# A change to a kernel

A Trainium2 kernel in raw Bass. Each change is traced through the code before it is run; then its result is given, and at the end why.

## The inputs

The reference program's inputs, by name, type and shape:

~~~text
L0_attn_x: float32 [32, 256, 128]
L0_attn_ln_w: float32 [128]
L0_attn_ln_b: float32 [128]
L0_attn_wq: float32 [16, 128, 8]
L0_attn_wk: float32 [16, 128, 8]
L0_attn_wv: float32 [16, 128, 8]
L0_attn_wo: float32 [128, 128]
L0_ffn_W: float32 [128, 128]
L0_ffn_b: float32 [128]
L0_ffn_lora_down: float32 [4, 100]
L0_ffn_lora_up: float32 [50, 4]
L0_ffn_down_aux: float32 [100, 128]
L0_ffn_up_aux: float32 [128, 50]
~~~

## The kernel

This version passes the check below. Parts that the changes do not touch are left out, as marked.

~~~python
from contextlib import ExitStack
import concourse.bass as bass
from concourse import mybir
F32 = mybir.dt.float32
BF16 = mybir.dt.bfloat16
ALU = mybir.AluOpType
ACT = mybir.ActivationFunctionType
AX = mybir.AxisListType
P = 128
BATCHES, SEQ, D = 32, 256, 128
HEADS = 16
HD = D // HEADS
NB = SEQ // P
# ... lines 14 to 17 left out
SCORE_ROWS = SPLIT_ROWS + MAX_PARTS
GROUP = 4
GROUPS = HEADS // GROUP
HALF = HEADS // 2
HALVES = HEADS // HALF
VW = P // GROUP
SUB = VW // 2
VBLOCK = VW + SUB
# ... lines 26 to 28 left out
RING = 4
STEP_FROM, LOOP_FROM, LOOP_TO, STEP_TO = 2, 8, 28, 29
RANK, DDIM, UDIM = 4, 100, 50
# ... lines 32 to 46 left out
def head(slot):
    return slot // HALF * HALF + 2 * (slot % GROUP) + slot % HALF // GROUP
# ... lines 49 to 51 left out
        self.static = isinstance(base, int)
    def runs(self, offset):
        return not self.static or 0 <= self.base + self.u + offset < BATCHES
# ... lines 55 to 60 left out
    def done(self, offset, per=1, extra=0):
        c = self.u + offset + 1
        if self.static:
            return per * min(max(0, self.base + c), BATCHES + extra)
        if (c, per) not in self.cache:
            self.cache[c, per] = self.eng.snap((self.base + c) * per if per > 1 else self.base + c)
        return self.cache[c, per]
# ... lines 68 to 71 left out
    for it in range(STEP_FROM, LOOP_FROM):
# ... lines 73 to 77 left out
    for it in range(LOOP_TO, STEP_TO):
        step(Iteration(eng, it, 0, {}))
    last(Iteration(eng, 0, 0, {}))
def build(nc, x, ln_w, ln_b, wq, wk, wv, wo, w_t, bias, down_t, up_t, down_aux, up_aux_t, out):
    with ExitStack() as ctx:
# ... lines 83 to 88 left out
        def bank(name):
            return ctx.enter_context(nc.psum_tensor(name, [P, 512], F32))
        max_bank = [bank(f"max_bank{i}") for i in range(2)]
        score_bank = [bank(f"score_bank{i}") for i in range(SCORE_BANKS)]
        pv_bank = bank("pv_bank")
        bank6 = bank("bank6")
        bank7 = bank("bank7")
# ... lines 96 to 122 left out
        v_ext = [sb(f"v_ext{i}", [P, NB, HEADS, VBLOCK]) for i in range(RING)]
# ... lines 124 to 130 left out
        pv_s = [sb(f"pv_s{i}", [P, SEQ]) for i in range(HALVES)]
# ... lines 132 to 158 left out
        s_v, s_vx = sem("v_in_bank6"), sem("v_ext_ready")
# ... lines 160 to 165 left out
        s_pv, s_pvs = sems("pv_in_bank_group", GROUPS), sems("pv_copied_half", HALVES)
# ... lines 167 to 200 left out
        def _(sp):
# ... lines 202 to 230 left out
            def expand(it, o):
# ... lines 232 to 241 left out
                for half in range(HALVES):
                    heads = slice(half * HALF, half * HALF + HALF)
                    if half == 0:
# ... lines 245 to 247 left out
                    for turn in range(PARTS):
                        a, n = turn * PART_ROWS, PART_ROWS + (MAX_PARTS if turn == PARTS - 1 else 0)
                        sp.dma_start(qx[r][a:a + n, heads, :], q[0:n, heads, :]).then_inc(s_expand[half], 16)
                    if half == 0:
                        sp.wait_ge(s_stored, it.done(o, STORES))
                    for turn in range(PARTS):
                        a = turn * PART_ROWS
                        sp.dma_start(kx[r][a:a + PART_ROWS, heads, :],
                                     k[turn * HD:turn * HD + PART_ROWS, heads, :]).then_inc(s_expand[half], 16)
# ... lines 257 to 260 left out
            def expand_first_queries(half):
                if half == 0:
# ... lines 263 to 265 left out
                heads = slice(half * HALF, half * HALF + HALF)
                q = q_rows[0].rearrange("(r h) s -> r h s", h=HEADS)
                for turn in range(PARTS):
                    a, n = turn * PART_ROWS, PART_ROWS + (MAX_PARTS if turn == PARTS - 1 else 0)
                    sp.dma_start(qx[0][a:a + n, heads, :], q[0:n, heads, :]).then_inc(s_expand[half], 16)
# ... lines 271 to 349 left out
        def _(pool):
# ... lines 351 to 377 left out
            def fill_v(slot):
                pool.memset(v_ext[slot][:, :, :, :], 0.0).then_inc(s_vfill, 1)
                pool.wait_ge(s_vfill, 2 * slot + 1)
                pool.memset(v_ext[slot][:, :, :, SUB + HD:SUB + HD + 1], 1.0).then_inc(s_vfill, 1)
# ... lines 382 to 395 left out
            def normalize(to, source, p, first, signal):
                for n in range(NB):
                    ins = pool.tensor_scalar(to[:, n, :], source[:, n, :], mv[p][:, first + n, 0:1],
                                             rs[p][:, first + n:first + n + 1], ALU.subtract, ALU.mult)
                ins.then_inc(signal, 1)
# ... lines 401 to 421 left out
            def mask(it, o, group):
                pool.wait_ge(s_exp[GROUP * group + GROUP - 1], it.done(o))
                if not it.static:
                    alone(pool, "pool")
                t = probs[:, GROUP * group:GROUP * group + GROUP, :].rearrange("p h (c s) -> p (h c) s", s=SEQ)[:, :, 0:P]
                pool.affine_select(out=t, in_=t, compare_op=ALU.is_ge, fill=0.0, base=0,
                                   pattern=[[0, GROUP * NB], [1, P]], channel_multiplier=-1)\
                    .then_inc(s_mask[group], 1)
# ... lines 430 to 459 left out
                rstd(at, 4)
                mask(at, 0, 0)
                mask(at, 0, 1)
                split_maxima(at, 1)
                normalize_x(at, 4)
                third_parts(at, 3)
                mask(at, 0, 2)
                mask(at, 0, 3)
                rstd(at, 5)
                mask(at, 1, 0)
                normalize_x(at, 5)
                split_maxima(at, 2)
                third_parts(at, 4)
                mask(at, 1, 1)
                mask(at, 1, 2)
            def step(it):
                if it.runs(-1):
                    mask(it, -1, 3)
                if it.runs(0):
                    mask(it, 0, 0)
                    mask(it, 0, 1)
                if it.runs(1):
                    split_maxima(it, 1)
                if it.runs(3):
                    third_parts(it, 3)
                if norms(it, 4):
                    rstd(it, 4)
                if it.runs(4):
                    normalize_x(it, 4)
                if it.runs(0):
                    mask(it, 0, 2)
            def last(at):
                mask(at, 29, 0)
                mask(at, 28, 3)
                split_maxima(at, 30)
                mask(at, 29, 1)
                rstd(at, 33)
                mask(at, 29, 2)
                mask(at, 29, 3)
                mask(at, 30, 0)
                mask(at, 30, 1)
                split_maxima(at, 31)
                rstd(at, 34)
                mask(at, 30, 2)
                mask(at, 30, 3)
                mask(at, 31, 0)
                rstd(at, 35)
                mask(at, 31, 1)
                mask(at, 31, 2)
                mask_last_heads(HEADS - GROUP, GROUP - 1)
                mask_last_heads(HEADS - 1, 1)
                last_rstd(1, 29, True)
                last_rstd(2, 30, False)
                last_rstd(3, 30, True)
                last_rstd(4, 31, False)
                last_rstd(5, 31, True)
            iterate(pool, first, step, last)
        @block.scalar
        def _(act):
            def exp(it, o, h):
                act.wait_ge(s_score[h], it.done(o))
                if h % GROUP == 0 and (it.static or h in (8,)):
                    act.wait_ge(s_pv[h // GROUP], it.done(o - 1))
                act.activation(probs[:, h, 0:PW], score_bank[SCORE_BANK[h]][:, 0:PW], ACT.Exp, scale=SCALE / Q_SCALE)\
                    .then_inc(s_exp[h], 1)
            def copy_maxT(it, o):
                act.wait_ge(s_mTp, it.done(o))
                if it.static:
# ... lines 528 to 538 stand in the diff
                act.wait_ge(s_stored, it.done(o - 1, STORES))
                act.activation(parts[:, 0, :, :], bank6[:, :].rearrange("p (a s) -> p a s", a=2), ACT.Copy)\
                    .then_inc(s_p1, 1)
            def second_parts(it, o):
                act.wait_ge(s_rest, it.done(o))
                act.activation(parts[:, 1, :, :], rest[:, :, :], ACT.Copy).then_inc(s_p2, 1)
            def first_parts_half(which):
                act.wait_ge((s_q0, s_qk)[which], 1)
                act.activation(parts[:, 0, which, :], (score_bank[0], bank6)[which][:, 0:SEQ], ACT.Copy)\
                    .then_inc((s_p1q, s_p1)[which], 1)
            def second_parts_half(which):
                act.wait_ge((s_restq, s_rest)[which], 1)
                act.activation(parts[:, 1, which, :], rest[:, which, :], ACT.Copy).then_inc((s_p2q, s_p2)[which], 1)
            def store_first_keys():
                act.wait_ge(s_p3, 1)
                for first, n in ((0, PARTS), (PARTS, PARTS - 1)):
                    act.dma_start(k_rows[0][first * P:(first + n) * P, :].rearrange("(i p) s -> p i s", p=P),
                                  parts[:, 0:n, 1, :]).then_inc(s_stored, 16)
            def expand_first_keys(half):
                if half == 0:
                    act.wait_ge(s_slot[0], 2)
                    act.wait_ge(s_stored, STORES)
                heads = slice(half * HALF, half * HALF + HALF)
                k = k_rows[0].rearrange("(r h) s -> r h s", h=HEADS)
                for turn in range(PARTS - (half == 0)):
                    a = turn * PART_ROWS
                    act.dma_start(kx[0][a:a + PART_ROWS, heads, :], k[turn * HD:turn * HD + PART_ROWS, heads, :])\
                        .then_inc(s_expand[half], 16)
            def fill_queries(slot):
                act.wait_ge(s_mask_made, N_MASKS)
                act.activation(qx[slot][64:P, :, :].rearrange("p h (n s) -> p (h n) s", s=P),
                               mask_q[64:P, :].rearrange("p (o s) -> p o s", o=1).to_broadcast([64, HEADS * NB, P]),
                               ACT.Copy).then_inc(s_slot[slot], 1)
            def fill_keys(slot):
                act.wait_ge(s_mask_made, N_MASKS)
                act.activation(kx[slot][64:P, :, :].rearrange("p h (n s) -> p (h n) s", s=P),
                               mask_k[64:P, :].rearrange("p (o s) -> p o s", o=1).to_broadcast([64, HEADS * NB, P]),
                               ACT.Copy).then_inc(s_slot[slot], 1)
            def copy_v(it, o):
                act.wait_ge(s_v, it.done(o))
                if it.static:
                    act.wait_ge(s_vfill, 2 * min(RING, it.base + o + 1))
                    act.wait_ge(s_pv[GROUPS - 1], it.done(o - RING))
                act.activation(v_ext[it.ring(o)][:, :, :, SUB:SUB + HD],
                               bank7[:, 0:SEQ].rearrange("p (n h e) -> p n h e", n=NB, h=HEADS), ACT.Copy)\
                    .then_inc(s_vx, 1)
            def scale_yT(it, o):
                act.wait_ge(s_xT, it.done(o))
                if it.static:
                    act.wait_ge(s_w1, N_W1)
                    act.wait_ge(s_v, it.done(o - 1))
                act.activation(yT[:, :], bank6[:, 0:SEQ], ACT.Identity, bias=lnb_s[:, :], scale=lnw_s[:, :])\
                    .then_inc(s_yT, 1)
            def copy_attnT(it, o):
                act.wait_ge(s_aT, it.done(o))
                if it.static:
                    act.wait_ge(s_wo, it.done(o - 1))
                act.activation(attnT[:, :], bank7[:, 0:SEQ], ACT.Copy).then_inc(s_aTs, 1)
            def copy_zT(it, o):
                act.wait_ge(s_zT, it.done(o))
                if it.static:
                    act.wait_ge(s_ff, it.done(o - 1))
                act.activation(zT[:, :], bank6[:, 0:SEQ], ACT.Copy).then_inc(s_zTs, 1)
            def normalize_f(it, o, *made):
                act.wait_ge(*(made or (s_rs, turns(it, o - F_AT))))
                act.wait_ge(s_st, it.done(o - 2, 16))
                r = rs[it.parity(o - F_AT)]
                for n in range(NB):
                    ins = act.activation(y[it.parity(o)][:, n, :], f[it.parity(o)][:, n, :], ACT.Copy,
                                         scale=r[:, 2 * NB + n:2 * NB + n + 1])
                ins.then_inc(s_y, 1)
            def first(at):
# ... lines 611 to 617 left out
                copy_v(at, 0)
                expand_first_keys(0)
                expand_first_keys(1)
                first_parts(at, 1)
                second_parts(at, 1)
                copy_v(at, 1)
                scale_yT(at, 2)
                fill_keys(2)
                fill_queries(2)
                first_parts(at, 2)
                second_parts(at, 2)
                copy_v(at, 2)
                copy_maxT(at, 0)
                scale_yT(at, 3)
                exp(at, 0, 0)
                exp(at, 0, 1)
                exp(at, 0, 2)
                exp(at, 0, 3)
                exp(at, 0, 4)
                first_parts(at, 3)
                exp(at, 0, 5)
                exp(at, 0, 6)
                exp(at, 0, 7)
                exp(at, 0, 8)
                exp(at, 0, 9)
                exp(at, 0, 10)
                exp(at, 0, 11)
                copy_maxT(at, 1)
                copy_v(at, 3)
                second_parts(at, 3)
                exp(at, 0, 12)
                exp(at, 0, 13)
                copy_pv(at, 0, 0)
                exp(at, 0, 14)
                scale_yT(at, 4)
                exp(at, 0, 15)
                exp(at, 1, 0)
                exp(at, 1, 1)
                exp(at, 1, 2)
                exp(at, 1, 3)
                exp(at, 1, 4)
                exp(at, 1, 5)
                first_parts(at, 4)
                exp(at, 1, 6)
                exp(at, 1, 7)
                exp(at, 1, 8)
                copy_pv(at, 0, 1)
                second_parts(at, 4)
                exp(at, 1, 9)
                exp(at, 1, 10)
                copy_v(at, 4)
                copy_maxT(at, 2)
                exp(at, 1, 11)
                exp(at, 1, 12)
                exp(at, 1, 13)
                scale_yT(at, 5)
                exp(at, 1, 14)
                copy_pv(at, 1, 0)
                exp(at, 1, 15)
                exp(at, 2, 0)
                copy_attnT(at, 0)
                exp(at, 2, 1)
                exp(at, 2, 2)
                exp(at, 2, 3)
                copy_zT(at, 0)
                exp(at, 2, 4)
                exp(at, 2, 5)
                exp(at, 2, 6)
                exp(at, 2, 7)
                first_parts(at, 5)
                exp(at, 2, 8)
                second_parts(at, 5)
                copy_v(at, 5)
                copy_pv(at, 1, 1)
                copy_maxT(at, 3)
                exp(at, 2, 9)
                exp(at, 2, 10)
            def step(it):
                if it.runs(0):
# ... lines 697 to 703 stand in the diff
                    exp(it, 1, 0)
                if it.runs(-1):
                    copy_attnT(it, -1)
                if it.runs(1):
                    exp(it, 1, 1)
                    exp(it, 1, 2)
                    exp(it, 1, 3)
                if it.runs(4):
                    scale_yT(it, 4)
                if it.runs(1):
                    exp(it, 1, 4)
                    exp(it, 1, 5)
                if it.runs(-1):
                    copy_zT(it, -1)
                if it.runs(1):
                    exp(it, 1, 6)
                    exp(it, 1, 7)
                if it.runs(4):
                    first_parts(it, 4)
                if it.runs(1):
                    exp(it, 1, 8)
                if it.runs(4):
                    second_parts(it, 4)
                if it.runs(0):
                    copy_pv(it, 0, 1)
                if it.runs(4):
                    copy_v(it, 4)
                if it.runs(2):
                    copy_maxT(it, 2)
                if it.runs(1):
                    exp(it, 1, 9)
                if it.runs(-3):
                    normalize_f(it, -3)
                if it.runs(1):
                    exp(it, 1, 10)
            def last(at):
                exp(at, 29, 11)
                copy_attnT(at, 28)
                exp(at, 29, 12)
                exp(at, 29, 13)
                exp(at, 29, 14)
                exp(at, 30, 0)
                exp(at, 29, 15)
                exp(at, 30, 1)
                exp(at, 30, 2)
                exp(at, 30, 3)
                copy_pv(at, 29, 0)
                exp(at, 30, 4)
                exp(at, 30, 5)
                copy_zT(at, 28)
                exp(at, 30, 6)
                exp(at, 30, 7)
                exp(at, 30, 8)
                exp(at, 30, 9)
                exp(at, 30, 10)
                exp(at, 30, 11)
                copy_pv(at, 29, 1)
                copy_maxT(at, 31)
                exp(at, 30, 12)
                exp(at, 30, 13)
                normalize_f(at, 26)
                exp(at, 30, 14)
                exp(at, 30, 15)
                copy_pv(at, 30, 0)
                copy_attnT(at, 29)
                exp(at, 31, 0)
                exp(at, 31, 1)
                exp(at, 31, 2)
                exp(at, 31, 3)
                exp(at, 31, 4)
                normalize_f(at, 27)
                exp(at, 31, 5)
                exp(at, 31, 6)
                exp(at, 31, 7)
                copy_pv(at, 30, 1)
                copy_zT(at, 29)
                exp(at, 31, 8)
                exp(at, 31, 9)
                exp(at, 31, 10)
                exp(at, 31, 11)
                exp(at, 31, 12)
                exp(at, 31, 13)
                exp(at, 31, 14)
                copy_pv(at, 31, 0)
                exp(at, 31, 15)
                copy_pv(at, 31, 1)
                copy_zT(at, 30)
                normalize_f(at, 29, s_lrs, 1)
                copy_attnT(at, 31)
                normalize_f(at, 30, s_lrs, 3)
                copy_zT(at, 31)
            for tile, dram in first_weights:
                act.dma_start(tile[:, :], dram[:, :]).then_inc(s_w1, 16)
            act.wait_ge(s_ones, 1)
            act.activation(warm[:, :], ones_row[:, :], ACT.Exp)
            iterate(act, first, step, last)
        @block.vector
        def _(dve):
# ... lines 802 to 804 left out
            for t in mv:
                ins = dve.memset(t[:, :, :], 1.0)
            ins.then_inc(s_mvinit, 1)
            dve.wait_ge(s_mvinit, 1)
            def low_rank(stage):
                dve.wait_ge(s_low, stage + 1)
                if stage == 0:
                    dve.tensor_copy(bias_t[:, :], pv_bank[:, 0:D])
                    dve.tensor_copy(low1[:, :], pv_bank[0:RANK, D:2 * D]).then_inc(s_lowc, 1)
                elif stage == 1:
                    dve.tensor_copy(low2[:, :], pv_bank[0:UDIM, 0:D]).then_inc(s_lowc, 1)
                elif stage == 2:
                    dve.wait_ge(s_w, N_W)
                    dve.tensor_tensor(wd_s[:, :], pv_bank[:, 0:D], w_raw[:, :], ALU.add).then_inc(s_lowc, 1)
# ... lines 819 to 821 left out
                elif stage == 3:
                    dve.tensor_copy(bias_s[:, :], pv_bank[:, D:2 * D])
                    dve.tensor_copy(wc_s[:, :], pv_bank[:, 0:D]).then_inc(s_lowc, 1)
                else:
                    dve.tensor_copy(wf_s[:, :], pv_bank[:, 0:D]).then_inc(s_lowc, 1)
# ... lines 827 to 839 left out
            def normalize_x(it, o):
# ... lines 841 to 843 left out
                for n in range(NB):
                    ins = dve.tensor_scalar(xhat[:, n, :], xa[it.ring(o)][:, n, :], mv[p][:, n, 0:1], rs[p][:, n:n + 1],
                                            ALU.subtract, ALU.mult)
                ins.then_inc(s_xhat, 1)
            def copy_attnT(it, o):
                dve.wait_ge(s_aT, it.done(o))
                dve.wait_ge(s_wo, it.done(o - 1))
                dve.tensor_copy(attnT[:, :], bank7[:, 0:SEQ]).then_inc(s_aTs, 1)
# ... lines 852 to 855 left out
            def normalize_f(it, o, *made):
# ... lines 857 to 860 left out
                for n in range(NB):
                    ins = dve.tensor_scalar(y[it.parity(o)][:, n, :], f[it.parity(o)][:, n, :], r[:, 2 * NB + n:2 * NB + n + 1], None,
                                            ALU.mult)
                ins.then_inc(s_y, 1)
            def norm_stats(it, o):
                if it.static:
                    dve.wait_ge(s_mv, turns(it, o - 1))
                for k, (offset, loaded, per) in enumerate(((o, s_xa, 16), (o + Z_AT, s_z, 1), (o + F_AT, s_f, 1))):
                    if it.runs(offset):
                        source = (xa[it.ring(offset)], z, f[it.parity(offset)])[k]
                        dve.wait_ge(loaded, it.done(offset, per))
                        for n in range(NB):
                            ins = dve.bn_stats(st[:, k * NB + n, :], source[:, n, :])
                ins.then_inc(s_stat, 1)
            def norm_aggregate(it, o):
# ... lines 876 to 882 left out
                for k, offset in enumerate((o, o + Z_AT, o + F_AT)):
                    if it.runs(offset):
                        for n in range(NB):
                            ins = dve.bn_aggr(mv[it.parity(o)][:, k * NB + n, :], st[:, k * NB + n, :])
                ins.then_inc(s_mv, 1)
            def last_norm(nth, o, of_f):
# ... lines 889 to 895 left out
                for n in range(NB):
                    ins = dve.bn_stats(st[:, k * NB + n, :], source[:, n, :])
                ins.then_inc(s_lstat, 1)
# ... lines 899 to 902 left out
                for n in range(NB):
                    ins = dve.bn_aggr(mv[p][:, k * NB + n, :], st[:, k * NB + n, :])
                ins.then_inc(s_lmv, 1)
# ... lines 906 to 923 left out
            def pvT(bank):
                return bank[:, 0:SEQ].rearrange("p (n c w) -> p n c w", n=NB, c=HALF)
            def reciprocals(it, o, half, bank=bank7):
                dve.wait_ge(s_ot[half], it.done(o))
                dve.reciprocal(rden[half][:, :, :], pvT(bank)[:, :, :, HD]).then_inc(s_rden[half], 1)
            def divide(it, o, half, bank=bank7):
                dve.wait_ge(s_rden[half], it.done(o))
# ... lines 931 to 934 left out
                dve.tensor_tensor(attn[:, :, half * HALF * HD:(half + 1) * HALF * HD].rearrange("p n (c e) -> p n c e", c=HALF),
                                  pvT(bank)[:, :, :, 0:HD],
                                  rden[half][:, :, :].rearrange("p n (c o) -> p n c o", o=1).to_broadcast([P, NB, HALF, HD]),
                                  ALU.mult).then_inc(s_norm[half], 1)
# ... lines 939 to 946 left out
            def residual(it, o):
# ... lines 948 to 951 left out
                dve.scalar_tensor_tensor(out=z[:, :, :], in0=xr[it.parity(o)][:, :, :], scalar=2.0,
                                         in1=bank7[:, 0:SEQ].rearrange("p (n d) -> p n d", n=NB),
                                         op0=ALU.mult, op1=ALU.add).then_inc(s_z, 1)
            def scale_ff(it, o, bank=bank7, made=()):
# ... lines 956 to 962 left out
                for n in range(NB):
                    ins = dve.scalar_tensor_tensor(out=f[it.parity(o)][:, n, :], in0=bank[:, n * D:n * D + D],
                                                   scalar=r[:, NB + n:NB + n + 1], in1=bias_s[:, :],
                                                   op0=ALU.mult, op1=ALU.add)
                ins.then_inc(s_f, 1)
# ... lines 968 to 1130 left out
                last_norm(1, 29, True)
                residual(at, 30)
                reciprocals(at, 31, 0, max_bank[0])
                divide(at, 31, 0, max_bank[0])
                last_norm(2, 30, False)
                reciprocals(at, 31, 1, score_bank[0])
                divide(at, 31, 1, score_bank[0])
                scale_ff(at, 30, max_bank[1], (s_lrs, 2))
                last_norm(3, 30, True)
                residual(at, 31)
                last_norm(4, 31, False)
                scale_ff(at, 31, max_bank[0], (s_lrs, 4))
                last_norm(5, 31, True)
                normalize_f(at, 31, s_lrs, 5)
            iterate(dve, first, step, last)
        @block.tensor
        def _(pe):
            def low_rank(stage):
                if stage == 0:
                    pe.wait_ge(s_ones, 1)
                    pe.wait_ge(s_w, N_W)
                    pe.matmul(pv_bank[:, 0:D], bias_row[:, :], ones_row[:, :], start=True, stop=True)
                    ins = pe.matmul(pv_bank[0:RANK, D:2 * D], down_s[:, :], daux_s[:, :], start=True, stop=True)
                elif stage == 1:
                    pe.wait_ge(s_lowc, 1)
                    ins = pe.matmul(pv_bank[0:UDIM, 0:D], up_s[:, :], low1[:, :], start=True, stop=True)
                elif stage == 2:
                    pe.wait_ge(s_lowc, 2)
                    ins = pe.matmul(pv_bank[:, 0:D], low2[:, :], uaux_s[:, :], start=True, stop=True)
                elif stage == 3:
                    pe.wait_ge(s_lowc, 4)
                    pe.matmul(pv_bank[:, D:2 * D], bias_t[:, :], center[:, :], start=True, stop=True)
                    ins = pe.matmul(pv_bank[:, 0:D], wi_s[:, :], center[:, :], start=True, stop=True)
                else:
                    pe.wait_ge(s_lowc, 5)
                    ins = pe.matmul(pv_bank[:, 0:D], wc_s[:, :], center[:, :], start=True, stop=True)
                ins.then_inc(s_low, 1)
            def bank_free(it, *users):
                for signal, offset in users:
                    if it.runs(offset):
                        pe.wait_ge(signal, it.done(offset))
                        return
            def max_scores(it, o, unit):
                q, k = qx[it.ring(o)], kx[it.ring(o)]
                quad, kind = unit // 3, unit % 3
                if unit % (UNITS // HALVES) == 0:
                    pe.wait_ge(s_expand[unit // (UNITS // HALVES)], it.done(o, EXPAND))
                pe.wait_ge(s_mread[(unit - 2) % UNITS], it.done(o if unit >= 2 else o - 1))
                b = max_bank[unit % 2]
                if kind == 0:
                    for g in range(GROUP):
                        h = quad * GROUP + g
                        ins = pe.matmul(b[:, g * P:g * P + P], q[:, h, 0:P], k[:, h, 0:P], start=True, stop=True)
                else:
                    for g in range(2):
                        h = quad * GROUP + 2 * (kind - 1) + g
                        pe.matmul(b[:, g * SEQ:g * SEQ + P], q[:, h, P:SEQ], k[:, h, P:SEQ], start=True, stop=True)
                        ins = pe.matmul(b[:, g * SEQ + P:g * SEQ + SEQ], q[0:SCORE_ROWS, h, P:SEQ],
                                        k[0:SCORE_ROWS, h, 0:P], start=True, stop=True)
                ins.then_inc(s_mscore[unit], 1)
            def scores(it, o, h):
                q, k, i = qx[it.ring(o)], kx[it.ring(o)], head(h)
                if h == 0:
                    pe.wait_ge(s_mrow, it.done(o, MAX_ROWS))
                last = last_in_bank(h)
                if it.static or h > 0:
                    pe.wait_ge(s_exp[last % HEADS], it.done(o if last >= 0 else o - 1))
                b = score_bank[SCORE_BANK[h]]
# ... lines 1199 to 1219 stand in the diff
                ins.then_inc(s_pv[group], 1)
            def transpose2(to, source, signal):
                for n in range(NB):
                    ins = pe.transpose(to[:, n * P:n * P + P], source(n), ident[:, :])
                ins.then_inc(signal, 1)
            def linear(to, source, weight, signal):
                for n in range(NB):
                    ins = pe.matmul(to[:, n * D:n * D + D], source[:, n * P:n * P + P], weight[:, :],
                                    start=True, stop=True)
                ins.then_inc(signal, 1)
            def pv_last_heads(first, n):
                pe.wait_ge(s_mask[GROUPS - 1], BATCHES + (first + n == HEADS))
                window = slice(0, VW)
                for b in range(NB):
                    for h in range(first, first + n):
                        g = h % GROUP
                        ins = pe.matmul(pv_bank[VW * g:VW * g + VW, b * P:SEQ], v_ext[(BATCHES - 1) % RING][:, b, head(h), window],
                                        probs[:, h, 0:SEQ] if b == 0 else probs[:, h, SEQ:PW],
                                        start=False, stop=b == NB - 1, skip_group_check=True)
# ... lines 1239 to 1246 stand in the diff
                    pe.wait_ge(s_norm[0], it.done(o))
                if it.static:
                    pe.wait_ge(s_norm[1], it.done(o))
                transpose2(bank7, lambda n: attn[:, n, :], s_aT)
            def project(it, o):
                pe.wait_ge(s_aTs, it.done(o))
                linear(bank7, attnT, wo_s, s_wo)
            def z_transpose(it, o):
                if it.static:
                    pe.wait_ge(s_z, it.done(o))
                transpose2(bank6, lambda n: z[:, n, :], s_zT)
            def feed_forward(it, o, bank=bank7):
                if it.static:
                    pe.wait_ge(s_zTs, it.done(o))
                linear(bank, zT, wf_s, s_ff)
            def keep_busy(n):
                for _ in range(n):
                    pe.matmul(score_bank[1][:, :], ident_b[:, :],
                              ident_b[:, :].rearrange("p (o s) -> p o s", o=1).to_broadcast([P, GROUP, P]),
                              start=True, stop=True)
            def x_transpose(it, o):
                pe.wait_ge(s_xhat, it.done(o))
                transpose2(bank6, lambda n: xhat[:, n, :], s_xT)
            def queries_keys(it, o):
                if it.static:
                    pe.wait_ge(s_wqt, 1)
                if it.static:
                    pe.wait_ge(s_yT, it.done(o))
                pe.matmul(bank6[:, 0:SEQ], wq_t[:, :], yT[:, :], start=True, stop=True)
                pe.matmul(bank6[:, SEQ:2 * SEQ], wk_s[:, :], yT[:, :], start=True, stop=True).then_inc(s_qk, 1)
            def first_queries():
                pe.wait_ge(s_wqt, 1)
                pe.wait_ge(s_yT, 1)
                pe.matmul(score_bank[0][:, 0:SEQ], wq_t[:, :], yT[:, :], start=True, stop=True).then_inc(s_q0, 1)
            def first_keys():
                pe.wait_ge(s_yT, 1)
                pe.matmul(bank6[:, 0:SEQ], wk_s[:, :], yT[:, :], start=True, stop=True).then_inc(s_qk, 1)
            def values(it, o):
                if it.static:
                    pe.wait_ge(s_w, N_W)
                    pe.wait_ge(s_yT, it.done(o))
                linear(bank7, yT, wv_s, s_v)
            def max_transpose(it, o):
                pe.wait_ge(s_mp2, it.done(o))
                for n in range(NB):
                    ins = pe.transpose(bank6[:, :].bitcast(BF16)[:, n * P:n * P + P], mpart[:, n, :], ident_b[:, :])
                ins.then_inc(s_mTp, 1)
            def first(at):
                keep_busy(8)
                x_transpose(at, 0)
                keep_busy(1)
                first_queries()
                pe.wait_ge(s_yT, at.done(0))
                first_keys()
                values(at, 0)
                low_rank(0)
                keep_busy(5)
                pe.wait_ge(s_rest, at.done(0))
                x_transpose(at, 1)
                keep_busy(2)
                pe.wait_ge(s_yT, at.done(1))
                queries_keys(at, 1)
                pe.wait_ge(s_vx, at.done(0))
                values(at, 1)
                keep_busy(14)
                max_scores(at, 0, 0)
                max_scores(at, 0, 1)
# ... lines 1314 to 1325 left out
                pe.wait_ge(s_vx, at.done(1))
                values(at, 2)
# ... lines 1328 to 1371 left out
                pe.wait_ge(s_vx, at.done(2))
                values(at, 3)
                scores(at, 0, 11)
                pv(at, 0, 0)
# ... lines 1376 to 1380 left out
                pv(at, 0, 1)
# ... lines 1382 to 1389 left out
                max_scores(at, 2, 5)
                pe.wait_ge(s_vx, at.done(3))
                pv_transpose(at, 0, 0)
                max_scores(at, 2, 6)
                scores(at, 1, 0)
                scores(at, 1, 1)
                max_scores(at, 2, 7)
                scores(at, 1, 2)
                scores(at, 1, 3)
                pv(at, 0, 2)
                max_scores(at, 2, 8)
                scores(at, 1, 4)
                scores(at, 1, 5)
                pe.wait_ge(s_yT, at.done(4))
                queries_keys(at, 4)
                max_scores(at, 2, 9)
                scores(at, 1, 6)
                scores(at, 1, 7)
                max_scores(at, 2, 10)
                scores(at, 1, 8)
                pv(at, 0, 3)
                max_scores(at, 2, 11)
                pe.wait_ge(s_norm[0], at.done(0))
                values(at, 4)
                scores(at, 1, 9)
                scores(at, 1, 10)
                scores(at, 1, 11)
                pv(at, 1, 0)
                pe.wait_ge(s_rest, at.done(4))
                max_transpose(at, 2)
                max_scores(at, 3, 0)
                scores(at, 1, 12)
                max_scores(at, 3, 1)
                scores(at, 1, 13)
                pe.wait_ge(s_vx, at.done(4))
                pv_transpose(at, 0, 1)
                max_scores(at, 3, 2)
                max_scores(at, 3, 3)
                scores(at, 1, 14)
                pe.wait_ge(s_mT, at.done(2))
                x_transpose(at, 5)
                max_scores(at, 3, 4)
                pv(at, 1, 1)
                max_scores(at, 3, 5)
                scores(at, 1, 15)
                scores(at, 2, 0)
                pe.wait_ge(s_norm[1], at.done(0))
                attn_transpose(at, 0)
                max_scores(at, 3, 6)
                scores(at, 2, 1)
                max_scores(at, 3, 7)
                scores(at, 2, 2)
                scores(at, 2, 3)
                pe.wait_ge(s_aTs, at.done(0))
                project(at, 0)
                max_scores(at, 3, 8)
                scores(at, 2, 4)
                max_scores(at, 3, 9)
                pe.wait_ge(s_yT, at.done(5))
                z_transpose(at, 0)
                pe.wait_ge(s_z, at.done(0))
                pv_transpose(at, 1, 0)
                scores(at, 2, 5)
                scores(at, 2, 6)
                max_scores(at, 3, 10)
                pe.wait_ge(s_zTs, at.done(0))
                queries_keys(at, 5)
                scores(at, 2, 7)
# ... lines 1458 to 1474 stand in the diff
                        bank_free(it, (s_rest, 3), (s_zTs, -2), (s_yT, 3), (s_mT, 0))
                    else:
                        pe.wait_ge(s_rest, it.done(3))
# ... lines 1478 to 1483 stand in the diff
                if it.runs(-1):
                    if it.static:
                        bank_free(it, (s_vx, 3), (s_norm[0], -1), (s_z, -2), (s_aTs, -2), (s_f, -3), (s_norm[1], -2))
# ... lines 1487 to 1495 stand in the diff
                    scores(it, 0, 12)
                    scores(it, 0, 13)
                if it.runs(2):
                    max_scores(it, 2, 3)
                if it.runs(-2):
                    if it.static:
                        bank_free(it, (s_norm[1], -1), (s_vx, 3), (s_norm[0], -1), (s_z, -2), (s_aTs, -2), (s_f, -3))
                    else:
                        pe.wait_ge(s_norm[1], it.done(-1))
                    feed_forward(it, -2)
                if it.runs(0):
                    scores(it, 0, 14)
                if it.runs(2):
                    max_scores(it, 2, 4)
                if it.runs(0):
                    scores(it, 0, 15)
                if it.runs(1):
                    scores(it, 1, 0)
                if it.runs(2):
                    max_scores(it, 2, 5)
                if it.runs(4):
                    if it.static:
                        bank_free(it, (s_mT, 1), (s_rest, 3), (s_zTs, -2), (s_yT, 3))
                    x_transpose(it, 4)
                if it.runs(-1):
                    if it.static:
                        bank_free(it, (s_f, -2), (s_norm[1], -1), (s_vx, 3), (s_norm[0], -1), (s_z, -2), (s_aTs, -2))
                    else:
                        pe.wait_ge(s_f, it.done(-2))
                    attn_transpose(it, -1)
                if it.runs(1):
                    scores(it, 1, 1)
                    scores(it, 1, 2)
                if it.runs(2):
                    max_scores(it, 2, 6)
                if it.runs(1):
                    scores(it, 1, 3)
                if it.runs(-1):
                    if it.static:
                        bank_free(it, (s_f, -2), (s_norm[1], -1), (s_vx, 3), (s_norm[0], -1), (s_z, -2))
                    project(it, -1)
                if it.runs(2):
                    max_scores(it, 2, 7)
                if it.runs(1):
                    scores(it, 1, 4)
                    scores(it, 1, 5)
                if it.runs(2):
                    max_scores(it, 2, 8)
                if it.runs(1):
                    scores(it, 1, 6)
                if it.runs(0):
                    if it.static:
                        bank_free(it, (s_z, -1), (s_aTs, -1), (s_f, -2), (s_norm[1], -1), (s_vx, 3), (s_norm[0], -1))
                    else:
                        pe.wait_ge(s_z, it.done(-1))
                    pv_transpose(it, 0, 0)
                if it.runs(-1):
                    if it.static:
                        bank_free(it, (s_yT, 4), (s_mT, 1), (s_rest, 3), (s_zTs, -2))
                    else:
                        pe.wait_ge(s_yT, it.done(4))
                    z_transpose(it, -1)
                if it.runs(2):
                    max_scores(it, 2, 9)
                if it.runs(1):
                    scores(it, 1, 7)
                    scores(it, 1, 8)
                if it.runs(2):
# ... lines 1564 to 1572 left out
            def last(at):
                scores(at, 29, 9)
                pv(at, 28, 2)
                pv(at, 28, 3)
# ... lines 1577 to 1585 left out
                pv(at, 29, 0)
# ... lines 1587 to 1599 left out
                pv(at, 29, 1)
# ... lines 1601 to 1613 left out
                pv(at, 29, 2)
# ... lines 1615 to 1623 left out
                pv(at, 29, 3)
# ... lines 1625 to 1631 left out
                pv(at, 30, 0)
# ... lines 1633 to 1635 left out
                pv(at, 30, 1)
# ... lines 1637 to 1645 left out
                pv(at, 30, 2)
# ... lines 1647 to 1651 left out
                pv(at, 30, 3)
# ... lines 1653 to 1659 left out
                pv(at, 31, 0)
# ... lines 1661 to 1668 left out
                pv(at, 31, 1)
                scores(at, 31, 15)
                project(at, 30)
                pv(at, 31, 2)
# ... lines 1673 to 1724 left out
~~~

## The check

Each version is built for the chip and then run in the instruction-level simulator with its race detector on. The run must end, and the outputs must be finite and agree with the reference within bounds. A version can fail by a data race, a semaphore race, a deadlock, NaN or inf, wrong values, a read of memory that it has not written, or a refusal by the build. The simulator fills memory that was never written with NaN and refuses most reads of bytes that still belong to an earlier tile. The race detector takes semaphore waits and drains, with what follows from them, as order. Queue order serves between TensorE's matmuls and transposes, except in the row-tile case below; on another engine it does not order a compute instruction's write after an earlier compute instruction's read, whatever the distance. It also counts as data races, when nothing orders them, two engines on one PSUM bank and 32-partition quadrant, reads included; two matmuls from different row tiles of one tiling mode into one bank and quadrant; and two Pool instructions in which different Q7 cores both read or both write the same 16 partitions, the cores being counted from each operand's start partition. A wait on an engine's compute instruction covers its earlier compute instructions. Most reads of SBUF or PSUM bytes last written under another tensor's name are refused, padding included.

## Change 1, to the kernel above

~~~diff
--- before.py
+++ after.py
@@ -528,11 +528,11 @@
                     act.wait_ge(s_mrow, it.done(o - 1, MAX_ROWS))
                 act.activation(mT[:, :], bank6[:, :].bitcast(BF16)[0:MAX_PARTS * HEADS, 0:SEQ], ACT.Copy)\
                     .then_inc(s_mT, 1)
-            def copy_pv(it, o, half):
+            def copy_pv(it, o, half, bank=pv_bank):
                 act.wait_ge(s_pv[2 * half + 1], it.done(o))
                 if it.static:
                     act.wait_ge(s_ot[half], it.done(o - 1))
-                act.activation(pv_s[half][:, :], pv_bank[:, 0:SEQ], ACT.Copy).then_inc(s_pvs[half], 1)
+                act.activation(pv_s[half][:, :], bank[:, 0:SEQ], ACT.Copy).then_inc(s_pvs[half], 1)
             def first_parts(it, o):
                 act.wait_ge(s_qk, it.done(o))
                 act.wait_ge(s_q_stored, it.done(o - 1, 16))
@@ -697,7 +697,7 @@
                     exp(it, 0, 11)
                     exp(it, 0, 12)
                     exp(it, 0, 13)
-                    copy_pv(it, 0, 0)
+                    copy_pv(it, 0, 0, bank7)
                     exp(it, 0, 14)
                     exp(it, 0, 15)
                 if it.runs(1):
@@ -1199,21 +1199,22 @@
                 pe.matmul(b[:, 0:SEQ], k[0:SCORE_ROWS, i, 0:P], q[0:SCORE_ROWS, i, :], start=True, stop=True)
                 pe.matmul(b[:, SEQ:PW], k[0:SCORE_ROWS, i, P:SEQ], q[0:SCORE_ROWS, i, P:SEQ],
                           start=True, stop=True).then_inc(s_score[h], 1)
-            def pv(it, o, group):
+            def pv(it, o, group, bank=pv_bank):
                 r, sub = it.ring(o), group % 2
                 pe.wait_ge(s_mask[group], it.done(o))
                 if it.static:
                     if it.base + o == 0:
                         pe.wait_ge(s_lowc, 6)
-                    if group == 0:
-                        pe.wait_ge(s_vx, it.done(o))
-                    if sub == 0:
-                        pe.wait_ge(s_pvs[1 - group // 2], it.done(o - 1 + group // 2))
+                if group == 0:
+                    pe.wait_ge(s_vx, it.done(o))
+                if sub == 0:
+                    pe.wait_ge(s_pvs[0], it.done(o - 1 + group // 2))
+                    pe.wait_ge(s_pvs[1], it.done(o - 1))
                 window = slice(0, VW) if sub else slice(SUB, SUB + VW)
                 for n in range(NB):
                     for g in range(GROUP):
                         h = GROUP * group + g
-                        ins = pe.matmul(pv_bank[VW * g:VW * g + VW, n * P:SEQ], v_ext[r][:, n, head(h), window],
+                        ins = pe.matmul(bank[VW * g:VW * g + VW, n * P:SEQ], v_ext[r][:, n, head(h), window],
                                         probs[:, h, 0:SEQ] if n == 0 else probs[:, h, SEQ:PW],
                                         start=(n == 0 and sub == 0), stop=(n == NB - 1 and sub == 1),
                                         skip_group_check=True)
@@ -1239,8 +1240,7 @@
                 if first + n == HEADS:
                     ins.then_inc(s_pv[GROUPS - 1], 1)
             def pv_transpose(it, o, half, bank=bank7):
-                if it.static or half in ():
-                    pe.wait_ge(s_pvs[half], it.done(o))
+                pe.wait_ge(s_pvs[half], it.done(o))
                 transpose2(bank, lambda n: pv_s[half][:, n * P:n * P + P], s_ot[half])
             def attn_transpose(it, o):
                 if it.static:
@@ -1458,17 +1458,19 @@
                 max_scores(at, 3, 11)
                 scores(at, 2, 8)
             def step(it):
+                if it.runs(0):
+                    scores(it, 0, 9)
                 if it.runs(-1):
                     pv(it, -1, 2)
                     pv(it, -1, 3)
-                if it.runs(3):
+                if it.runs(0):
                     if it.static:
                         bank_free(it, (s_norm[0], -1), (s_z, -2), (s_aTs, -2), (s_f, -3), (s_norm[1], -2), (s_vx, 2))
                     else:
                         pe.wait_ge(s_norm[0], it.done(-1))
-                    values(it, 3)
+                    pv(it, 0, 0, bank7)
+                    pv(it, 0, 1, bank7)
                 if it.runs(0):
-                    scores(it, 0, 9)
                     scores(it, 0, 10)
                 if it.runs(1):
                     if it.static:
@@ -1478,6 +1480,9 @@
                     max_transpose(it, 1)
                 if it.runs(0):
                     scores(it, 0, 11)
+                if it.runs(3):
+                    pe.wait_ge(s_pvs[0], it.done(0))
+                    values(it, 3)
                 if it.runs(2):
                     max_scores(it, 2, 0)
                     max_scores(it, 2, 1)
@@ -1487,9 +1492,6 @@
                     else:
                         pe.wait_ge(s_vx, it.done(3))
                     pv_transpose(it, -1, 1)
-                if it.runs(0):
-                    pv(it, 0, 0)
-                    pv(it, 0, 1)
                 if it.runs(2):
                     max_scores(it, 2, 2)
                 if it.runs(0):
~~~

### Trace

1. Hunks in order.
 - ACT `copy_pv` gains `bank=pv_bank` and reads `bank[:, 0:SEQ]`. Its waits (`s_pv`, static `s_ot`) and its increment `s_pvs[half]` stay.
 - ACT `step`: `copy_pv(it, 0, 0, bank7)`, at its old place between `exp(it, 0, 13)` and `exp(it, 0, 14)`.
 - PE `pv` gains `bank`. The `s_vx` wait is no longer static-only. The wait on `s_pvs[1 - group // 2]` becomes waits on `s_pvs[0]` and `s_pvs[1]`, for every `sub == 0`.
 - PE `pv_transpose` always waits on `s_pvs[half]`.
 - PE `step`: `scores(it, 0, 9)` moves to the front. `pv(it, 0, 0, bank7)` and `pv(it, 0, 1, bank7)` take the place of `values(it, 3)`.
 - `values(it, 3)` moves after `scores(it, 0, 11)`, behind `pe.wait_ge(s_pvs[0], it.done(0))`.
 - The old `pv(it, 0, 0)` and `pv(it, 0, 1)` after `pv_transpose(it, -1, 1)` go.

2. Which batches use which bank? `iterate` runs `step` from it = 2 (STEP_FROM), with its final static steps ending at 28. `first` on PE issues `pv(at, 1, 0)` and `pv(at, 1, 1)` into `pv_bank`, and ACT's `copy_pv(at, 1, 0)` reads `pv_bank`. Step 2 writes batch 2, half 0, into bank7 and ACT step 2 copies bank7. In `last`, `pv(at, 29, 0)` and `copy_pv(at, 29, 0)` both default to `pv_bank`. Half 1 stays in `pv_bank` throughout: step it+1 writes it with `pv(it, -1, 2)` and `pv(it, -1, 3)`, and ACT reads it with `copy_pv(it, 0, 1)`. Writers and readers name the same banks.

3. Is bank7 free when pv writes it in step 2? The last bank7 use printed in `first` is `pv_transpose(at, 1, 0)`, read by DVE `reciprocals` and `divide`. The `bank_free` list begins with `(s_norm[0], -1)`; batch 1 runs, so PE waits for `s_norm[0]` >= 2, the increment of `divide` on batch 1, half 0. `divide` itself waits on `s_rden[half]`, so the reciprocal is covered as well. The loop branch waits on the same value.

4. Accumulation in bank7. Each `g` writes 32 partitions, one quadrant, with `start` on `n == 0 and sub == 0`. The Trainium skill's page on PSUM says such a flag clears the whole bank on the quadrants written. The two pv calls are adjacent, and no other bank7 matmul stands between them, so group 1 adds onto group 0's bits. The operands keep the shapes they had in `pv_bank`.

5. Entry waits of `pv(it, 0, 0, bank7)` in step 2: `s_mask[0]` >= 3, `s_vx` >= 3, `s_pvs[0]` >= done(-1) = 2, `s_pvs[1]` >= 2. The count 2 of `s_pvs[0]` comes from `copy_pv(at, 1, 0)` in ACT's `first`. The count 2 of `s_pvs[1]` comes from `copy_pv(at, 1, 1)`, after `exp(at, 2, 8)`; its input `s_pv[3]` >= 2 is met by `pv(it, -1, 3)`, issued just before on PE, and `scores(at, 2, 8)` is issued in `first`. The parts and copy_v calls ahead of it in ACT's `first` concern batch 5; `queries_keys(at, 5)` is printed in PE's `first`. The PE line for `values(at, 5)` is not `values(it, 3)` of step 3 but that of step 2, since 2 + 3 = 5.

6. That last fact matters: ACT's `first` has `copy_v(at, 5)` before `copy_pv(at, 1, 1)`. `copy_v(at, 5)` waits on `s_v` >= 6. The printed PE `first` issues values for batches 0, 1, 2, 3 and 4, the last in `values(at, 4)` after `pe.wait_ge(s_norm[0], at.done(0))`. None for batch 5 appears in the printed stretch from there to `scores(at, 2, 8)`, which is continuous up to the head of `step`. So `values` for batch 5 is the call in step 2.

7. Follow step 2 on PE with that in mind: `scores(it, 0, 9)`, `pv(it, -1, 2)`, `pv(it, -1, 3)`, then `pv(it, 0, 0, bank7)`, which waits on `s_pvs[1]` >= 2. The increment needed is `copy_pv(at, 1, 1)` on ACT, queued behind `copy_v(at, 5)`, which needs `s_v` = 6, which needs `values(it, 3)` on PE, now placed after this pv. ACT executes in order (the Trainium skill's page on PSUM calls its queue strict FIFO), and PE's wait stands ahead of the values matmuls in its own stream. Each holds the other. Before the change `values(it, 3)` came ahead of the half-0 pv, so ACT could pass `copy_v(at, 5)`.

8. Is there another source for either count? `s_v` is incremented only through `linear(bank7, yT, wv_s, s_v)` in `values`. The increments of `s_pvs` shown are those of `copy_pv`; ACT's `first` reaches the second half-1 copy only after `copy_v(at, 5)`. The cycle has no printed way out.

9. Remaining place: the new `pe.wait_ge(s_pvs[0], it.done(0))` before `values(it, 3)`. In step 2 it asks for 3, from `copy_pv(it, 0, 0, bank7)`. ACT queues that copy behind `exp(it, 0, 12)` and `exp(it, 0, 13)`, which wait on `s_score[12]` and `s_score[13]` >= 3. PE issues `scores(it, 0, 12)` and `scores(it, 0, 13)` only after values, three max_scores and `pv_transpose(it, -1, 1)`. `first` stops at `scores(at, 2, 8)`, so those heads have no earlier issue. This is a second cycle, and it recurs in any step: PE waits for the copy, and the copy waits for scores later on PE.

10. `pv_transpose(it, -1, 1)` now waits on `s_pvs[1]` >= done(-1) in the loop too. The count is one that pv already requires earlier in the step, so this adds no new block.

11. `scores(it, 0, 9)` at the front: it waits on an exp of an earlier head or batch through `last_in_bank`, whose body is left out. It is also issued ahead of the pv of heads 8 to 15 of the previous batch, whose `probs[:, 9, :]` ACT would overwrite in `exp(it, 0, 9)`. That exp carries no wait of its own on `s_pv[2]`, but ACT runs `exp(it, 1, 8)` first, whose static wait `h in (8,)` covers group 2. The move opens no new overlap in SBUF.

12. Weighing. Batches, banks, accumulation and the freeing of bank7 agree. At least two circular waits remain, both of these in step 2 and independent of timing: first pv against `copy_v(at, 5)`, then `s_pvs[0]` against `exp(it, 0, 12)`. The first is met first, and the second would stop the kernel alone. No race or bad value appears on the way there in the printed lines. The forecast is that PE and ACT wait on each other for ever.

Verdict before the run: it deadlocks (chance of passing: 2 in 100).

### Result

The version deadlocked.

~~~text
DeadlockException: Deadlock detected!
simulate(): machine quiescent with 45 timeline(s) still parked — deadlock:
  core 0 I-1597: parked on SemWait { wait: SyncWait { sync_type: semaphore, id: 140, ant_name: Some("v_in_bank6"), wait_mode: sem_ge_imm, wait_value: Some(6), wait_reg: None }, receive_overhead_ns: 4 }
  core 0 I-232: parked on SemWait { wait: SyncWait { sync_type: semaphore, id: 169, ant_name: Some("maxT_ready"), wait_mode: sem_ge_imm, wait_value: Some(4), wait_reg: None }, receive_overhead_ns: 0 }
  core 0 I-2762: parked on SemWait { wait: SyncWait { sync_type: semaphore, id: 214, ant_name: Some("pvT_in_bank_half1"), wait_mode: sem_ge_imm, wait_value: Some(2), wait_reg: None }, receive_overhead_ns: 7 }
  core 0 I-4347: parked on SemWait { wait: SyncWait { sync_type: semaphore, id: 212, ant_name: Some("pv_copied_half1"), wait_mode: sem_ge_imm, wait_value: Some(2), wait_reg: None }, receive_overhead_ns: 29 }
[cut]
~~~

## Trying a fix

Steps 6 and 7 found it: `v_in_bank6` >= 6 is ACT's `copy_v(at, 5)`, and `pv_copied_half1` >= 2 is PE's bank7 `pv` wait. Step 9's cycle follows. Values must precede that `pv`, and bank7's next writer must wait after scores 12 and 13.

~~~diff
--- before.py
+++ after.py
@@ -1464,9 +1464,12 @@
                     pv(it, -1, 2)
                     pv(it, -1, 3)
-                if it.runs(0):
+                if it.runs(3):
                     if it.static:
                         bank_free(it, (s_norm[0], -1), (s_z, -2), (s_aTs, -2), (s_f, -3), (s_norm[1], -2), (s_vx, 2))
                     else:
                         pe.wait_ge(s_norm[0], it.done(-1))
+                    values(it, 3)
+                if it.runs(0):
+                    pe.wait_ge(s_vx, it.done(3))
                     pv(it, 0, 0, bank7)
                     pv(it, 0, 1, bank7)
@@ -1481,21 +1484,15 @@
                 if it.runs(0):
                     scores(it, 0, 11)
-                if it.runs(3):
-                    pe.wait_ge(s_pvs[0], it.done(0))
-                    values(it, 3)
                 if it.runs(2):
                     max_scores(it, 2, 0)
                     max_scores(it, 2, 1)
+                if it.runs(0):
+                    scores(it, 0, 12)
+                    scores(it, 0, 13)
                 if it.runs(-1):
-                    if it.static:
-                        bank_free(it, (s_vx, 3), (s_norm[0], -1), (s_z, -2), (s_aTs, -2), (s_f, -3), (s_norm[1], -2))
-                    else:
-                        pe.wait_ge(s_vx, it.done(3))
+                    pe.wait_ge(s_pvs[0], it.done(0))
                     pv_transpose(it, -1, 1)
                 if it.runs(2):
                     max_scores(it, 2, 2)
-                if it.runs(0):
-                    scores(it, 0, 12)
-                    scores(it, 0, 13)
                 if it.runs(2):
                     max_scores(it, 2, 3)
~~~

ACT can pass `copy_v` and reach the half-1 copy before the bank7 `pv`. The copy of bank7 then has scores 12 and 13 ahead of `pv_transpose(it, -1, 1)`, whose new wait on `s_pvs[0]` keeps the sums from being overwritten. The risks are a cycle through the left-out order of DVE, now that the transpose is later, and a loop wait that other lines relied on. The printed orders show neither, so passing is likely. Chance of passing: 80 in 100.

The patched version passed the check.

The run confirms that both cycles are gone, in static steps and in the loop; the patched version was not run on a chip. It cures the fault. The cause's two "must" hold only while ACT keeps its order. By the printed lines, the first cycle would also be broken by moving `copy_v(at, 5)` behind the half-1 copy `copy_pv(at, 1, 1)`, and the second by moving the half-0 copy ahead of `exp(it, 0, 12)` together with moving the `copy_v` that needs `values(it, 3)` behind that copy. The patch gives up the change's later `values(it, 3)`. The forecast rested partly on DVE's left-out order.

## Why change 1 failed

The rule is from the code and the Trainium skill's page on PSUM: on an in-order queue a wait blocks all that follows, the increment that another queue needs included. Before the change `values(it, 3)` preceded the half-0 pv, and bank7's next use did not depend on `copy_pv(it, 0, 0)`. A chip would hang too (not run): the waits are unsatisfiable.

The trace in hindsight. The forecast was right, and steps 6 and 7 decided it. Step 9's second cycle is real in the code; the patched version lacks it, since `values(it, 3)` no longer waits for the copy and `pv_transpose(it, -1, 1)` does so only after scores 12 and 13. One step is false. Step 11: "ACT runs `exp(it, 1, 8)` first, whose static wait": in that step this is head 8 of the next batch. Head 9 of step 2's batch follows `exp(at, 2, 8)`, and `h in (8,)` is the clause for non-static trips. Step 11 also rested on the left-out `last_in_bank`; PE's park at `s_pvs[1]` shows that `scores(it, 0, 9)` did not block there, and the patched version passed with it at the front.

To carry over. When work on an in-order queue comes to stand behind a wait, new or old, find the instruction on the other queue that makes the awaited increment. Check that neither it nor anything ahead of it on that queue needs work that still stands behind the wait, in the prologue as well as in the step. In the first cycle the wait on `s_pvs[1]` was an old one in static steps; `values(it, 3)` had moved behind it.
